# A change to a kernel

A Trainium2 kernel in raw Bass. Each change is traced through the code before it is run; then its result is given, and at the end why.

## The inputs

The reference program's inputs, by name, type and shape:

~~~text
x: float32 [8, 512, 256]
ctx_1024: float32 [8, 1601, 256]
L0_xattn_Wq: float32 [256, 256]
L0_xattn_bq: float32 [256]
L0_xattn_Wk: float32 [256, 256]
L0_xattn_bk: float32 [256]
L0_xattn_Wv: float32 [256, 256]
L0_xattn_bv: float32 [256]
L0_xattn_Wo: float32 [256, 256]
L0_xattn_bo: float32 [256]
L0_ffn_wq: float32 [256, 256]
L0_ffn_wk: float32 [256, 256]
L0_ffn_wv: float32 [256, 256]
L0_ffn_wo: float32 [256, 256]
L0_ffn_w_router: float32 [256, 8]
L0_ffn_wg: float32 [8, 256, 704]
L0_ffn_wu: float32 [8, 256, 704]
L0_ffn_wd: float32 [8, 704, 256]
L0_ffn_g1: float32 [256]
L0_ffn_g2: float32 [256]
~~~

## The kernel

This version passes the check below. Parts that the changes do not touch are left out, as marked.

~~~python
import concourse.bass as bass
from concourse import mybir
from contextlib import ExitStack
F32 = mybir.dt.float32
BF16 = mybir.dt.bfloat16
I32 = mybir.dt.int32
U32 = mybir.dt.uint32
ALU = mybir.AluOpType
ACT = mybir.ActivationFunctionType
AX = mybir.AxisListType
P = 128
DIM = 256
KC = DIM // P
HEADS = 16
HD = DIM // HEADS
GH = 4
GROUPS = HEADS // GH
GR = GH * HD
SEQ = 512
QT = SEQ // P
# ... lines 21 to 28 left out
MASKED = -1e30
# ... lines 30 to 33 left out
PAIRS = len(K_PARTS)
SROWS = PAIRS * HD
MROWS = SROWS + 3
# ... lines 37 to 40 left out
    def sb(self, name, shape, dt=F32, side="left"):
        return self.stack.enter_context(self.nc.sbuf_tensor(self.stage + name, shape, dt, side=side))
    def ps(self, name, shape, dt=F32):
        return self.stack.enter_context(self.nc.psum_tensor(self.stage + name, shape, dt))
    def sem(self, name):
        self.sems.append(self.stack.enter_context(self.nc.semaphore(self.stage + name)))
        return self.sems[-1]
# ... lines 48 to 51 left out
def prepare_weights(nc, w, keep):
    with ExitStack() as stack:
# ... lines 54 to 64 left out
        with nc.Block() as block:
# ... lines 66 to 110 left out
            def _(dve):
# ... lines 112 to 125 left out
                for n in ("ident", "mask_q", "before"):
# ... lines 127 to 146 left out
class Norms:
# ... lines 148 to 167 left out
    def mean_square(self, nc, dve, rows):
# ... lines 169 to 172 left out
        return nc.vector.tensor_tensor(self.ms[:, :], self.square[:, :], self.mv2[:, :, 1], ALU.add)
# ... lines 174 to 181 left out
def project_inputs(nc, ctx_in, x_in, k_parts, v_rows, q_parts, keep, batches, packs):
# ... lines 183 to 199 left out
    def steps(eng, body, ahead=1):
        with_next(eng, batches // 2, N, lambda now, later: body(Step(now), later and Step(later)), ahead)
    with ExitStack() as stack:
# ... lines 203 to 232 left out
        with nc.Block() as block:
            @block.sync
            def _(sp):
# ... lines 236 to 247 left out
                def step(st, later):
                    if later and st.tokens:
                        sp.wait_ge(norm_ready, st.row + 1)
                        load(later)
                    elif later:
                        sp.wait_ge(turned, st.n + 1)
                        load(later)
# ... lines 255 to 268 left out
                def step_and_packs(st, later):
                    step(st, later)
                    if later is None and not st.tokens:
# ... lines 272 to 284 left out
            def _(pe):
# ... lines 286 to 298 left out
                def step(st, later):
                    if later:
                        turn(later)
# ... lines 302 to 320 left out
            def _(dve):
# ... lines 322 to 340 left out
                def take_v(st):
                    dve.wait_ge(v_done, st.chunk + 1)
                    dve.wait_ge(v_sent[st.item % 2], (st.row * (CHUNKS // 2) + st.item // 2 + 1) * VSENT)
                    for t, m in st.tiles():
                        last = nc.vector.tensor_tensor(vb[st.item % 2][0:m, t, :], ps_v[0:m, t, :], keep["bv"][0:m, :],
                                                       ALU.add)
                    last.then_inc(v_ready, 1)
                def step(st, later):
                    if later:
                        copy(later)
# ... lines 351 to 363 left out
            def _(act):
                act.sem_inc(high_ready, 1)
                def step(st, later):
# ... lines 367 to 381 left out
            def _(pool):
                pool.sem_inc(low_ready, 2)
                packs.set_early_ones(pool)
                def step(st, later):
# ... lines 386 to 395 left out
class Unit:
    def __init__(self, i, r):
# ... lines 398 to 403 left out
        self.odd = r % 2
        self.buf = r % BUFS
# ... lines 406 to 409 left out
class Packs:
    def __init__(self, nc, stack, q_parts, k_parts, v_rows, kv, causal):
        self.nc, self.kv, self.causal = nc, kv, causal
        self.q_parts, self.k_parts, self.v_rows = q_parts, k_parts, v_rows
        self.p = Prog(nc, stack, "att_self_" if causal else "att_cross_")
        self.vbufs = 4 if causal else 2
        self.kp, self.qp = [], []
        for _ in range(BUFS if causal else BUFS - 1):
            self.add_pack(self.p)
        self.va = [self.p.sb(f"v_tiles{i}", [P, -(-kv // P), GH, VW]) for i in range(self.vbufs)]
        self.ones_set = self.p.sem("ones_set")
        self.kq_in = [self.p.sem(f"kq_in{i}") for i in range(BUFS)]
        self.v_in = [self.p.sem(f"v_in{i}") for i in range(self.vbufs)]
    def add_pack(self, p):
        i = len(self.kp)
        self.kp.append(p.sb(f"k_pack{i}", [P, GH, self.kv], BF16))
        self.qp.append(p.sb(f"q_pack{i}", [P, GH, SEQ], BF16))
    def vbuf(self, v):
        return v.r % self.vbufs
    def set_ones(self, pool, first, end):
        for kp in self.kp[first:end]:
            self.nc.gpsimd.memset(kp[SROWS:MROWS, :, :], 1.0).then_inc(self.ones_set, 1)
    def set_early_ones(self, pool):
        early = len(self.kp)
        self.set_ones(pool, 0, early)
        pool.wait_ge(self.ones_set, early)
        for va in self.va:
            self.nc.gpsimd.memset(va[:, :, :, HD + 1:VW], 0.0).then_inc(self.ones_set, 1)
            self.nc.gpsimd.memset(va[:, :, :, HD:HD + 1], 1.0).then_inc(self.ones_set, 1)
        pool.wait_ge(self.ones_set, early + 2 * self.vbufs)
    def load_kq(self, eng, v):
        for r in range(PAIRS):
            eng.dma_start(self.kp[v.buf][r * HD:(r + 1) * HD, :, :],
                         self.k_parts[v.batch, K_PARTS[r], :, :].rearrange("(d h) n -> d h n", d=HD)[:, v.heads, :],
                         max_dma_last_dim=self.kv * 2).then_inc(self.kq_in[v.buf], 16)
            eng.dma_start(self.qp[v.buf][r * HD:(r + 1) * HD, :, :],
                         self.q_parts[v.batch, Q_PARTS[r], :, :].rearrange("(d h) n -> d h n", d=HD)[:, v.heads, :],
                         max_dma_last_dim=SEQ * 2).then_inc(self.kq_in[v.buf], 16)
    def load_v(self, eng, v):
        for j in range(GH):
            src = self.v_rows[v.batch, :, v.columns.start + j * HD:v.columns.start + (j + 1) * HD]
            if self.kv >= P:
                eng.dma_start(self.va[self.vbuf(v)][:, 0:self.kv // P, j, 0:HD],
                             src[0:self.kv // P * P, :].rearrange("(t p) v -> p t v", p=P))\
                  .then_inc(self.v_in[self.vbuf(v)], 16)
            if self.kv % P:
                eng.dma_start(self.va[self.vbuf(v)][0:self.kv % P, self.kv // P, j, 0:HD], src[self.kv // P * P:self.kv, :])\
                  .then_inc(self.v_in[self.vbuf(v)], 16)
def attention(nc, packs, out_rows, kv, causal, keep, units, beside=None):
    tiles = [(t, min(P, kv - t * P)) for t in range(-(-kv // P))]
    NT = len(tiles)
    STEPS = NT * GH
    RING = 8
    LAG = 5
    VBUFS = packs.vbufs
    if causal:
        pieces = [(j, q, 0, 0, (q + 1) * P) for j in range(GH) for q in range(QT)]
        PIECES = 1
    else:
        PIECES = 4
        span = -(-kv // PIECES)
        starts = [min(i * (kv // PIECES), kv - span) for i in range(PIECES)]
        pieces = [(j, q, i, starts[i], span) for j in range(GH) for q in range(QT) for i in range(PIECES)]
    SBUFS = 4
    NP = len(pieces)
    SLOTS = NP + 1
    TAIL = 15
    KT = 3 if causal else 6
    step_of = [STEPS - TAIL + (k - NP) * STEPS / NP for k in range(NP)]
    EARLY = sum(s < 0 for s in step_of)
    assert EARLY > KT and (units - 4) % 4 == 0
    with ExitStack() as stack:
        p = Prog(nc, stack, packs.p.stage)
        late = BUFS - len(packs.kp)
        for _ in range(late):
            packs.add_pack(p)
        kp, qp, va = packs.kp, packs.qp, packs.va
        pr = p.sb("probs", [P, RING, SEQ])
        nmax = [p.sb(f"neg_max{i}", [P, GH * QT, PIECES]) for i in range(2)]
        nm = p.sb("neg_max_merged", [P, GH * QT])
        nm_rest = p.sb("neg_max_rest", [P, GH * QT])
# ... lines 491 to 496 stand in the diff
        ones_set, kq_in, v_in = packs.ones_set, packs.kq_in, packs.v_in
        m_rows_in = p.sem("m_rows_in")
        st_done = p.sem("st_done")
        exp_done = p.sem("exp_done")
        cut_done = p.sem("cut_done")
        pv_done = p.sem("pv_done")
        s_done = p.sem("s_done")
        s_read = p.sem("s_read")
        m_merged = p.sem("m_merged")
        m_step = p.sem("m_step")
        m_split = p.sem("m_split")
        m_read = p.sem("m_read")
        pool_turn = p.sem("pool_turn")
        o_read = p.sem("o_read")
        o_sent = [p.sem(f"o_sent{i}") for i in range(2)]
        KQ = 16 * 2 * PAIRS
        VLOADS = 16 * GH * ((1 if kv >= P else 0) + (1 if kv % P else 0))
        bank_of_step = [s % 3 for s in range(STEPS - 1)] + [1]
        assert STEPS % 3 == 1
        def bank_age(s):
            return next(d for d in range(1, 6) if bank_of_step[(s - d) % STEPS] == bank_of_step[s])
        def turn(v, k):
            return v.n * SLOTS + (k + (k >= KT) - 1)
        def bank_of(v, k):
            return (v.r * SLOTS + k + (k >= KT) - 1) % SBUFS
        def bank_of_max(v, last):
            return ((v.r + 1) * SLOTS - 1 + (0 if last else KT)) % SBUFS
        def in_order(u, after):
            out = []
            if after >= 1:
                out += [(step_of[k], "piece", u.next(1), k) for k in range(EARLY, NP)]
                out.append((step_of[NP - 1], "split", u.next(1), 0))
                if after >= 2:
                    out += [(step_of[k] + STEPS, "piece", u.next(2), k) for k in range(KT)]
                out.append((step_of[KT] + STEPS, "turn", u.next(1), int(after < 2)))
                if after >= 2:
                    out += [(step_of[k] + STEPS, "piece", u.next(2), k) for k in range(KT, EARLY)]
            return out
        def before_all():
            u0 = Unit(0, 0)
            out = [(0, "piece0", u0, k) for k in range(NP)] + [(0, "split", u0, 0)]
            out += [(0, "piece", u0.next(1), k) for k in range(KT)] + [(0, "turn", u0, 0)]
            return out + [(0, "piece", u0.next(1), k) for k in range(KT, EARLY)]
        with nc.Block() as block:
            @block.sync
            def _(sp):
                def send_out(v):
                    sp.wait_ge(o_read, v.n + 2)
                    sp.dma_start(out_rows[v.n, :, :], ob[v.odd][:, :]).then_inc(o_sent[v.odd], 16)
                def next_values(u, after, before):
                    if after >= VBUFS - 1:
                        if before:
                            sp.wait_ge(pv_done, u.n * STEPS + RING)
                        packs.load_v(sp, u.next(VBUFS - 1))
                def unit(u, after, before=True):
                    if not causal:
                        next_values(u, after, before)
                    if after >= 3:
                        if before:
                            sp.wait_ge(st_done, u.n * STEPS + RING)
                        packs.load_kq(sp, u.next(3))
                    if causal:
                        next_values(u, after, before)
                    if before:
                        send_out(u.next(-1))
                for k in range(2):
                    sp.sem_inc(o_sent[k], 16)
                for r in range(1, 3):
                    packs.load_kq(sp, Unit(0, r))
                for r in range(VBUFS - 1):
                    packs.load_v(sp, Unit(0, r))
                unit(Unit(0, 0), units - 1, False)
                for i in range(units // 4 - 1):
                    for r in range(1, 5):
                        unit(Unit(i, r), 3)
                for r in range(1, 4):
                    unit(Unit(units // 4 - 1, r), 3 - r)
                send_out(Unit(units // 4 - 1, 3))
                for k in range(2):
                    sp.wait_ge(o_sent[k], 16 * (units // 2 + 1))
            @block.tensor
            def _(pe):
                pe.sem_inc(st_done, RING)
                pe.sem_inc(pv_done, RING)
                def maxima(what, v, k):
                    if what in ("piece", "piece0"):
                        j, q, _, s, w = pieces[k]
                        bank = bank_of(v, k) if what == "piece" else k % SBUFS
                        if k == 0:
                            pe.wait_ge(kq_in[v.buf], v.loads(BUFS) * KQ)
                        if what == "piece" and k == KT + SBUFS - 1:
                            pe.wait_ge(m_read, v.n)
                        else:
# ... lines 590 to 599 stand in the diff
                        pe.wait_ge(m_split, v.n + 1)
                        nc.tensor.transpose(ps_s[bank_of_max(v, k)][:, 0:P // 2].bitcast(BF16),
                                            nm_parts[:, :, :].rearrange("p a q -> p (a q)"), keep["ident_b"][:, :])\
                          .then_inc(s_done, 1)
                def scores(u, s):
                    t, j = s // GH, s % GH
                    rows = tiles[t][1]
                    q0 = t * P if causal else 0
                    pe.wait_ge(exp_done, u.n * STEPS + s - bank_age(s) + 4)
                    mm = nc.tensor.matmul(ps_st[bank_of_step[s]][0:rows, q0:SEQ], kp[u.buf][0:MROWS, j, t * P:t * P + rows],
                                          qp[u.buf][0:MROWS, j, q0:SEQ], start=True, stop=True)
                    mm.then_inc(st_done, 1)
                def products(u, t):
                    rows = tiles[t][1]
                    q0 = t * P if causal else 0
                    if t == 0:
                        pe.wait_ge(v_in[packs.vbuf(u)], u.loads(VBUFS) * VLOADS)
                        pe.wait_ge(o_read, u.n + 1)
                    if causal:
                        pe.wait_ge(cut_done, u.n * STEPS + (t + 1) * GH)
                    else:
                        pe.wait_ge(exp_done, u.n * STEPS + t * GH + GH - 1 + 4)
                    for j in range(GH):
                        nc.tensor.matmul(ps_o[j * VW:(j + 1) * VW, q0:SEQ],
                                         va[packs.vbuf(u)][0:rows, t, j, :],
                                         pr[0:rows, (u.odd * STEPS + t * GH + j) % RING, q0:SEQ],
                                         start=(t == 0), stop=(t == NT - 1)).then_inc(pv_done, 1)
                def unit(u, after, before=True):
                    todo = in_order(u, after)
                    pe.wait_ge(m_rows_in, (u.n + 1) * 16 + 1)
                    for s in range(STEPS):
                        scores(u, s)
                        while todo and todo[0][0] < s + 0.5:
                            maxima(*todo.pop(0)[1:])
                        if s % GH == GH - 1:
                            if s >= GH:
                                products(u, s // GH - 1)
                            elif before:
                                products(u.next(-1), NT - 1)
                        while todo and (todo[0][0] < s + 1 or s == STEPS - 1):
                            maxima(*todo.pop(0)[1:])
                for event in before_all():
                    maxima(*event[1:])
                pe.wait_ge(ones_set, BUFS + 2 * VBUFS + 1)
                unit(Unit(0, 0), units - 1, False)
                for i in range(units // 4 - 1):
                    for r in range(1, 5):
                        unit(Unit(i, r), 3)
                for r in range(1, 4):
                    unit(Unit(units // 4 - 1, r), 3 - r)
                products(Unit(units // 4 - 1, 3), NT - 1)
            @block.vector
            def _(dve):
# ... lines 653 to 658 stand in the diff
                        nc.vector.tensor_reduce(nm[:, :], nmax[v.odd][:, :, :], AX.X, ALU.min).then_inc(m_merged, 1)
                    if what not in ("piece", "piece0"):
                        return
# ... lines 662 to 669 stand in the diff
                for event in before_all():
                    maxima(*event[1:])
                unit(Unit(0, 0), units - 1)
                for i in range(units // 4 - 1):
                    for r in range(1, 5):
                        unit(Unit(i, r), 3)
                for r in range(1, 4):
                    unit(Unit(units // 4 - 1, r), 3 - r)
            @block.gpsimd
            def _(pool):
                nc.gpsimd.memset(nm_parts[:, 3:, :], 0.0).then_inc(ones_set, 1)
                pool.wait_ge(ones_set, BUFS - late + 2 * VBUFS + 1)
                packs.set_ones(pool, BUFS - late, BUFS)
                pool.wait_ge(ones_set, BUFS + 2 * VBUFS + 1)
                LINKS = 3
                def split(v):
                    done = [0]
                    def link(ins):
                        done[0] += 1
                        ins.then_inc(m_step, 1)
                        pool.wait_ge(m_step, v.n * LINKS + done[0])
                    if PIECES > 1:
                        pool.wait_ge(m_merged, v.n + 1)
                        full = nm[:, :]
                    else:
                        pool.wait_ge(s_read, (v.n + 1) * NP + SBUFS)
                        full = nmax[v.odd][:, :, 0]
                    pool.sem_inc(pool_turn, 1)
                    link(nc.gpsimd.tensor_copy(nm_parts[:, 0, :], full))
                    link(nc.gpsimd.tensor_tensor(nm_rest[:, :], full, nm_parts[:, 0, :], ALU.subtract))
                    pool.sem_inc(pool_turn, 1)
                    link(nc.gpsimd.tensor_copy(nm_parts[:, 1, :], nm_rest[:, :]))
                    nc.gpsimd.tensor_tensor(nm_parts[:, 2, :], nm_rest[:, :], nm_parts[:, 1, :], ALU.subtract)\
                      .then_inc(m_split, 1)
                def cut_later(u, s):
                    q0 = s // GH * P
                    pool.wait_ge(exp_done, u.n * STEPS + s + 4)
                    pool.sem_inc(pool_turn, 1)
                    diagonal = pr[:, (u.odd * STEPS + s) % RING, q0:q0 + P]
                    nc.gpsimd.affine_select(out=diagonal, in_=diagonal, pattern=[[1, P]], base=0, channel_multiplier=-1,
                                            compare_op=ALU.is_ge, fill=0.0).then_inc(cut_done, 1)
                def unit(u, after):
                    for s in range(STEPS):
                        cut_later(u, s)
                        if s == 0 and after >= 1:
                            split(u.next(1))
                    if beside:
                        beside[1](pool, u.i + u.r // 4, u.r % 4)
                if causal:
                    split(Unit(0, 0))
                    unit(Unit(0, 0), units - 1)
                    for i in range(units // 4 - 1):
                        for r in range(1, 5):
                            unit(Unit(i, r), 3)
                    for r in range(1, 4):
                        unit(Unit(units // 4 - 1, r), 3 - r)
                else:
                    for i in range(units // 4):
                        for r in range(4):
                            split(Unit(i, r))
            @block.scalar
            def _(act):
                act.sem_inc(exp_done, 3)
                act.sem_inc(o_read, 1)
                act.sem_inc(m_rows_in, 1)
                assert 2 * STEPS % RING == 0
                def exponential(u, s):
                    t = s // GH
                    rows = tiles[t][1]
                    q0 = t * P if causal else 0
                    act.wait_ge(st_done, u.n * STEPS + s + 1 + RING)
                    act.wait_ge(pv_done, u.n * STEPS + s + 1)
                    nc.scalar.activation(pr[0:rows, (u.odd * STEPS + s) % RING, q0:SEQ],
                                         ps_st[bank_of_step[s]][0:rows, q0:SEQ], ACT.Exp).then_inc(exp_done, 1)
                def copy_max(v, last):
                    act.wait_ge(s_done, (v.n + 1) * SLOTS + (0 if last else KT))
                    act.wait_ge(m_rows_in, v.n * 16 + 1)
                    nc.scalar.copy(nm_rows[:, :], ps_s[bank_of_max(v, last)][0:3 * GH * QT, 0:P // 2]
                                   .bitcast(BF16)).then_inc(m_read, 1)
                def send_max(v):
                    act.wait_ge(m_read, v.n + 1)
                    act.dma_start(qp[v.buf][SROWS:MROWS, :, :].rearrange("a j n -> a (j n)"), nm_rows[:, :])\
                       .then_inc(m_rows_in, 16)
                def take_out(u):
                    act.wait_ge(pv_done, (u.n + 1) * STEPS + RING)
                    act.wait_ge(o_sent[u.odd], u.loads(2) * 16)
                    nc.scalar.copy(ob[u.odd][:, :], ps_o[:, :]).then_inc(o_read, 1)
# ... lines 757 to 808 left out
def project_self(nc, x_in, out_rows, inverse, x1_rows, h0_rows, q_parts, k_parts, v_rows, keep, batches, packs):
    with ExitStack() as stack:
# ... lines 811 to 861 left out
        with nc.Block() as block:
# ... lines 863 to 946 left out
            def _(dve):
# ... lines 948 to 953 left out
                def residual(b):
# ... lines 955 to 959 left out
                    nc.vector.tensor_tensor(x1[:, :, :], ps_o[:, :, :], xb[:, :, :], ALU.add).then_inc(x1_ready, 1)
# ... lines 961 to 1046 left out
            def _(pool):
# ... lines 1048 to 1050 left out
                def add_bias(b):
                    pool.wait_ge(x_came, (b + 1) * 16)
                    pool.wait_ge(x1_ready, b + 1)
                    for t in range(QT):
                        last = nc.gpsimd.tensor_tensor(xb[:, t, :], x[:, t, :], keep["bo"][:, :], ALU.add)
                    last.then_inc(xb_ready, 1)
                def add_rotated(w, b):
                    pool.wait_ge(rope_read, b * 2 + w + 3)
                    pool.wait_ge(rest_ready[w], b + 1)
                    nc.gpsimd.tensor_tensor(full[w][:, :, :], t1[w][:, :, :], t2[w][:, :, :], ALU.add)\
# ... lines 1061 to 1074 left out
def finish_self(nc, out_rows, x1_rows, h0_rows, y_rows, hn_rows, keep, batches):
# ... lines 1076 to 1078 left out
    with ExitStack() as stack:
# ... lines 1080 to 1121 left out
        with nc.Block() as block:
# ... lines 1123 to 1190 left out
            def _(dve):
# ... lines 1192 to 1202 left out
                def residual(b):
                    dve.wait_ge(o_done, b + 1)
                    dve.wait_ge(rows_in[b % 2], (b // 2 + 1) * 32)
                    nc.vector.tensor_tensor(h0[b % 2][:, :, :], ps_o[:, :, :], h0[b % 2][:, :, :], ALU.add)\
# ... lines 1207 to 1243 left out
            def _(pool):
                def add(b):
# ... lines 1246 to 1248 left out
                    nc.gpsimd.tensor_tensor(y[b % 2][:, :, :], x1[b % 2][:, :, :], h0[b % 2][:, :, :], ALU.add)\
# ... lines 1250 to 1258 left out
                unrolled(batches, ((0, add), (0, weigh)))
        p.clear()
def route(nc, wd, sums, keep, tokens):
# ... lines 1262 to 1267 left out
    with ExitStack() as stack:
# ... lines 1269 to 1274 left out
        row = p.sb("row_max", [P, T])
# ... lines 1276 to 1317 left out
        with nc.Block() as block:
            @block.vector
            def _(dve):
# ... lines 1321 to 1323 left out
                def reduce(out, a, op):
                    nc.vector.tensor_reduce(out, a, AX.X, op)
# ... lines 1326 to 1331 left out
                reduce(row[:, :], probs[:, :, :], ALU.add)
# ... lines 1333 to 1335 left out
                for k, pick in enumerate((first, second)):
# ... lines 1337 to 1341 left out
                    if k == 0:
                        nc.vector.scalar_tensor_tensor(out=probs[:, :, :], in0=pick[:, :, :], scalar=-2.0,
                                                       in1=probs[:, :, :], op0=ALU.mult, op1=ALU.add)
                        dve.drain()
                nc.vector.tensor_tensor(chosen[:, :, :], first[:, :, :], second[:, :, :], ALU.add)\
                  .then_inc(chosen_ready, 1)
                tt(row[:, :], top[0][:, :], top[1][:, :], ALU.add)
# ... lines 1349 to 1356 left out
                while step < T:
                    a, b = run[src], run[1 - src]
                    nc.vector.tensor_copy(b[:, 0:step, :], a[:, 0:step, :])
                    tt(b[:, step:T, :], a[:, step:T, :], a[:, 0:T - step, :], ALU.add)
# ... lines 1361 to 1365 left out
                reduce(used[:, :], compare[:, :, 0:n], ALU.add)
                tt(pairs[:, :, :], used[:, :].unsqueeze(1).broadcast_to([P, E, E]),
                   keep["lt8"][:, :].rearrange("p (a b) -> p a b", b=E), ALU.mult)
                reduce(begin[:, :], pairs[:, :, :], ALU.add)
                tt(end[:, :], begin[:, :], used[:, :], ALU.add)
                tt(tile_cmp[:, 0:TILES, :], over_e(keep["iota_tile"][:, 0:TILES], TILES),
                   end[:, :].unsqueeze(1).broadcast_to([P, TILES, E]), ALU.is_ge)
                reduce(tile_f[:, 0:TILES], tile_cmp[:, 0:TILES, :], ALU.add)
                nc.vector.tensor_scalar(expert[:, 0:TILES], tile_f[:, 0:TILES], E - 1.0, None, ALU.min)
                tt(place[:, :, :], total[:, :, :], ps_total[:, :, :], ALU.subtract)
                tt(place[:, :, :], place[:, :, :], ps_rank[:, :, :], ALU.add)
                nc.vector.scalar_tensor_tensor(out=place[:, :, :], in0=begin[:, :].unsqueeze(1).broadcast_to([P, T, E]),
                                               scalar=float(P), in1=place[:, :, :], op0=ALU.mult, op1=ALU.add)
                dve.drain()
                for k, pick in enumerate((first, second)):
                    tt(work[:, :, :], pick[:, :, :], place[:, :, :], ALU.mult)
                    reduce(slot_f[:, k, :], work[:, :, :], ALU.add)
# ... lines 1383 to 1405 left out
                nc.vector.tensor_scalar(token_f[:, :], ps_slots[:, 0, :], -1.0, 0.0, ALU.add, ALU.max)
# ... lines 1407 to 1409 left out
                tt(target_f[:, :], target_f[:, :], token_f[:, :], ALU.add)
# ... lines 1411 to 1461 left out
def experts(nc, hn_rows, sums, out, keep, tiles, tokens):
# ... lines 1463 to 1465 left out
    with ExitStack() as stack:
# ... lines 1467 to 1515 left out
        with nc.Block() as block:
# ... lines 1517 to 1526 left out
            def _(pool):
# ... lines 1528 to 1538 left out
                def add_up(t, first=False):
# ... lines 1540 to 1547 left out
                    pool.indirect_dma_start(out=sums, in_=y[t.par][:, :], in_offset=None, compute_op=ALU.add,
# ... lines 1549 to 1684 left out
CONSTANTS = (("ident", P), ("mask_q", P), ("before", P), ("cos_q", SEQ), ("sin_q", SEQ),
# ... lines 1686 to 1688 left out
def shape_constants():
    import numpy as np
    i = np.arange(P)
    later = (i[None, :] > i[:, None]).astype(np.float32) * np.float32(MASKED)
# ... lines 1693 to 1698 left out
    out = {
        "ident": np.eye(P, dtype=np.float32),
        "mask_q": later,
# ... lines 1702 to 1725 left out
def build(nc, a, out, batches=8):
# ... lines 1727 to 1743 left out
    with ExitStack() as stack:
        p = Prog(nc, stack, "top_")
        keep = {n: p.sb(f"keep_{n}", [P, KC, DIM]) for n in KEEP_SHAPES}
# ... lines 1747 to 1754 left out
        for n in ("ident", "mask_q", "before"):
# ... lines 1756 to 1799 left out
~~~

## The check

Each version is built for the chip and then run in the instruction-level simulator with its race detector on. The run must end, and the outputs must be finite and agree with the reference within bounds. A version can fail by a data race, a semaphore race, a deadlock, NaN or inf, wrong values, a read of memory that it has not written, or a refusal by the build. The simulator fills memory that was never written with NaN and refuses most reads of bytes that still belong to an earlier tile.

## Change 1, to the kernel above

~~~diff
--- before.py
+++ after.py
@@ -491,6 +491,9 @@
         nm_parts = p.sb("neg_max_parts", [P, P // (GH * QT), GH * QT], BF16)
         nm_rows = p.sb("neg_max_rows", [3 * GH * QT, P], BF16)
         ob = [p.sb(f"out_buf{i}", [P, SEQ]) for i in range(2)]
+        if causal:
+            later_set = p.sem("later_set")
+            later = p.sb("later_keys", [P, SEQ])
         ps_s = [p.ps(f"ps_s{i}", [P, SEQ]) for i in range(SBUFS)]
         ps_st = [p.ps(f"ps_st{i}", [P, SEQ]) for i in range(3)]
         ps_o = p.ps("ps_o", [P, SEQ])
@@ -590,10 +593,7 @@
                             turned_between = what == "piece" and KT <= k < KT + SBUFS - 1
                             pe.wait_ge(s_read, v.n * NP + (k + 1 + turned_between))
                         mm = nc.tensor.matmul(ps_s[bank][:, 0:w], qp[v.buf][0:SROWS, j, q * P:(q + 1) * P],
-                                              kp[v.buf][0:SROWS, j, s:s + w], start=True, stop=not causal)
-                        if causal:
-                            mm = nc.tensor.matmul(ps_s[bank][:, w - P:w], keep["ident_b"][:, :],
-                                                  keep["mask_q_b"][:, :], start=False, stop=True)
+                                              kp[v.buf][0:SROWS, j, s:s + w], start=True, stop=True)
                         mm.then_inc(s_done, 1)
                     elif what == "turn":
                         pe.wait_ge(s_read, (v.n + 1) * NP + (1 if k else KT + 1))
@@ -653,6 +653,10 @@
                 dve.sem_inc(s_read, SBUFS)
                 if beside and beside[0]:
                     beside[0](dve)
+                if causal:
+                    nc.vector.memset(later[:, 0:SEQ - P], 0.0).then_inc(later_set, 1)
+                    nc.vector.tensor_copy(later[:, SEQ - P:SEQ], keep["mask_q"]).then_inc(later_set, 1)
+                    dve.wait_ge(later_set, 2)
                 def maxima(what, v, k):
                     if what == "split" and PIECES > 1:
                         dve.wait_ge(s_read, (v.n + 1) * NP + SBUFS)
@@ -662,8 +666,12 @@
                     j, q, i, _, w = pieces[k]
                     at, bank = (turn(v, k), bank_of(v, k)) if what == "piece" else (k, k % SBUFS)
                     dve.wait_ge(s_done, at + 1)
-                    nc.vector.tensor_reduce(nmax[v.odd][:, j * QT + q, i:i + 1], ps_s[bank][:, 0:w], AX.X, ALU.max,
-                                            negate=True).then_inc(s_read, 1)
+                    to = nmax[v.odd][:, j * QT + q, i:i + 1]
+                    if causal:
+                        nc.vector.tensor_tensor_reduce(ps_s[bank][:, 0:w], ps_s[bank][:, 0:w], later[:, SEQ - w:SEQ],
+                                                       -1.0, 3.0e38, ALU.add, ALU.min, to).then_inc(s_read, 1)
+                    else:
+                        nc.vector.tensor_reduce(to, ps_s[bank][:, 0:w], AX.X, ALU.max, negate=True).then_inc(s_read, 1)
                 def unit(u, after):
                     for event in in_order(u, after):
                         maxima(*event[1:])
~~~

### Trace

1. The diff, hunk by hunk.
 - Hunk 1: for `causal` only, adds semaphore `later_set` and SBUF tensor `later`, [128, 512] fp32, 2048 bytes per partition.
 - Hunk 2: in PE `maxima`, the score matmul into `ps_s[bank]` always has `stop=True`. The second matmul, which read `ident_b` and `mask_q_b`, is gone.
 - Hunk 3: at the start of the DVE stream, for `causal`, a memset of `later[:, 0:384]`, a copy of `keep["mask_q"]` into `later[:, 384:512]`, and a wait on `later_set`.
 - Hunk 4: in DVE `maxima`, `tensor_tensor_reduce` replaces `tensor_reduce` for `causal`. It reads `ps_s[bank][:, 0:w]` and `later[:, SEQ - w:SEQ]`, writes `ps_s[bank][:, 0:w]` and accumulates into a column of `nmax`.

2. Hunk 1, names and space. The local `later` does not hide a name used elsewhere in the printed body of `attention`; `late` is a different name. The `step(st, later)` parameters belong to other functions. `p.sem` appends to the program's list as for every other semaphore. Growth is 2 KiB; the total cannot be formed because the beside and keep allocations are left out.

3. Hunk 2, the accumulation group. Before, the group was `start=True, stop=False` on columns 0:w, then `start=False, stop=True` on w-P:w. Now it is one matmul that starts and stops. For k=0, q=0, w=128; for k=3, q=3, w=512, one full bank of 2048 bytes. `mm` is still defined and `mm.then_inc(s_done, 1)` still gives one increment per piece, so `turn(v, k) + 1` and the `SLOTS` count do not move. The removed matmul carried no wait of its own.

4. Does the start flag still protect the bank now that DVE writes it? By the Trainium skill's PSUM page, VectorE writes neither set nor clear the written-bits, and a matmul with `first_mm` clears them and overwrites. Every score matmul has `start=True`, so masked negated values left by DVE are never added to. The transpose into `ps_s[bank_of_max(v, k)]` overwrites as well.

5. Hunk 3, ordering on DVE. The memset writes columns 0:384 and the copy writes 384:512; they are disjoint. Each increments `later_set` by 1, both on the same engine, and `dve.wait_ge(later_set, 2)` needs both. The first reader of `later` is in `before_all()`, issued after that wait. Only DVE reads `later`, so no other engine needs an order. The read-after-write hazard on one engine closes on this wait.

6. Who writes `keep["mask_q"]`, and is the bare operand legal? The printed lines show `"mask_q"` in `CONSTANTS` with width `P`, in `shape_constants`, and in two loops over `("ident", "mask_q", "before")`. The line that places it in `keep` is left out, as is the type of the entry: tensor or access pattern. Other constants, `keep["lt8"]` and `keep["iota_tile"]`, are reached through `keep` in `route`, so constants do live there in fp32. Whether a bare entry without `[:, :]` is accepted cannot be settled from the printed lines. If the entry is present, its [128, 128] fp32 shape matches `later[:, 384:512]`, and its writer is an earlier stage. This stays as the residual risk of a build refusal.

7. Hunk 4, mask geometry. For q=0, w=128, the slice is `later[:, 384:512]`: only the mask. For q=1, w=256, it is 256:512: 128 zeros, then the mask. For q=3 it is 0:512: 384 zeros, then the mask. The removed matmul added the mask to columns w-P:w, the same place. Is a transpose lost? The old form was identity.T @ mask, which is the mask itself, row = query. `qp` as stationary also puts queries on rows. `later = (i[None, :] > i[:, None])` masks keys after the query, so the direction agrees.

8. Arithmetic. The printed operands are scale -1.0, starting value 3.0e38, `ALU.add`, `ALU.min`. Read as scaling the elementwise sum before the reduction, this gives min over -(s + mask) = -max(s + mask), which is what `negate=True` with `ALU.max` gave. Masked elements become about 1e30, below 3.0e38 and inside fp32, and never the minimum because the diagonal is unmasked. Adding 0.0 leaves s unchanged. The fp32 mask against the bf16 one differs only in a value never selected. The Trainium skill does not say the argument order of this builder; eight positional arguments fit out, two inputs, scale, start, two operations and accumulator.

9. Operand rules. One tensor input is in PSUM and one in SBUF, so the limit of one PSUM tensor input is kept. The PSUM output is fp32, a 4-byte write. All operands start at partition 0. In-place use has equal access patterns for input and output, so no shifted overlap arises.

10. Does the new DVE write to `ps_s[bank]` race with PE or ACT? The DVE waits `s_done >= at + 1` first, so the matmul has finished. The next matmul in that bank waits `s_read`: for a middle piece of `v.n=0`, k=8, the printed count is `v.n * NP + (k + 1 + turned_between)` = 9 (k+1=9, beyond the turned window 3..6). The initial `SBUFS`=4 plus five reads reach 9, meaning pieces 0 to 4 are read. Banks: k=8 uses (8+1-1)%4=0; piece 4 uses (4+1-1)%4=0. So exactly the previous occupant is covered.

11. Inside the window: k=4 waits for 6, so pieces 0 and 1 are read; its bank 0 was held by piece 1 ((1-1)%4=0). k=6 takes the `m_read` path, since KT+SBUFS-1=6; its bank 2 is that of `bank_of_max(v, last=0)`, (17-1+3)%4=3 for the unit v.r=0, while pieces of the next unit r=1 use (17+6+1-1)%4=3. With the right r the banks agree: the previous occupant there is the transpose, read by ACT.

12. The transpose itself: it waits `s_read >= (v.n + 1) * NP + KT + 1` = 20 at v.n=0 with `k`=0, which is 16 reads of pieces plus 4 initial. All sixteen pieces of the current unit are read. With three next-unit pieces issued (`after >= 2`), the branch `k`=0 means reads 17 to 20 minus the 4 initial: pieces 0..15. Its bank 3 was last held by piece 15, (15+1-1)%4=3, so its DVE write has finished too.

13. `nmax` columns. For causal, `to` is `nmax[v.odd][:, j * QT + q, 0:1]`, [128, 1]. The increment sits on the instruction that writes both the bank and `to`, and Pool's `split` still waits `s_read >= (v.n + 1) * NP + SBUFS`. Sixteen columns, all written before that count. No increment is lost or doubled, so no cycle is added.

14. Weighing. Order, counts, banks and values all close. The riskiest new access is the in-place PSUM write, closed by `pe.wait_ge(s_read, v.n * NP + (k + 1 + turned_between))`. What remains open is the bare `keep["mask_q"]`, whose definition is left out, with a build refusal as the alternative. The forecast is a pass.

Verdict before the run: it passes the check (chance of passing: 70 in 100).

### Result

The version passed the check. It also gave the right result on a Trainium2 chip.

## Why change 1 passed

A near version failed with a data race:

~~~text
RaceCondition: Single-core race (core 0)
WRITE(att_self_unused) without proper synchronization with prior op WRITE(att_self_unused) which is DVE instruction #2598, but this WRITE is only synchronized with DVE instructions through #2597.
[cut]
~~~

From that version to this one:

~~~diff
--- before.py
+++ after.py
@@ -495,5 +495,4 @@
             later_set = p.sem("later_set")
             later = p.sb("later_keys", [P, SEQ])
-            unused = p.sb("unused", [P, SEQ], BF16)
         ps_s = [p.ps(f"ps_s{i}", [P, SEQ]) for i in range(SBUFS)]
         ps_st = [p.ps(f"ps_st{i}", [P, SEQ]) for i in range(3)]
@@ -670,5 +669,5 @@
                     to = nmax[v.odd][:, j * QT + q, i:i + 1]
                     if causal:
-                        nc.vector.tensor_tensor_reduce(unused[:, 0:w], ps_s[bank][:, 0:w], later[:, SEQ - w:SEQ],
+                        nc.vector.tensor_tensor_reduce(ps_s[bank][:, 0:w], ps_s[bank][:, 0:w], later[:, SEQ - w:SEQ],
                                                        -1.0, 3.0e38, ALU.add, ALU.min, to).then_inc(s_read, 1)
                     else:
~~~

The riskiest point is the full-size elementwise output of `tensor_tensor_reduce`, a write the old `tensor_reduce` did not make. This version sends it back into `ps_s[bank]`, a ring of four banks already handed over by semaphores. DVE waits `dve.wait_ge(s_done, at + 1)`. PE may refill the bank only after `pe.wait_ge(s_read, ...)`, or after `m_read` where a transpose came between. For first-unit piece 8, in bank 0, PE waits for 9: the initial 4 plus five reads, through piece 4, the bank's previous occupant. The later DVE write to that bank waits for piece 8's matmul, so it is ordered behind the earlier write.

The near version sent every output to one scratch, `unused[:, 0:w]`. `s_done` for the next piece can arrive without the previous DVE instruction having completed, because PE fills other banks ahead. The message reports a WRITE to `att_self_unused` synchronized only through DVE #2597 while the prior WRITE is #2598; likely these are consecutive executions of this instruction.

The rule comes from the message: DVE writes to the same bytes need synchronization. `start=True` makes the next matmul overwrite DVE's values, by the Trainium skill's PSUM page.

The trace in hindsight. The forecast was right. Step 10 decided it, with step 4 on the overwrite.

Step 10's "beyond the turned window 3..6" is false: `KT <= k < KT + SBUFS - 1` gives 3 to 5. Its bank expression is also not the one `v.n=0` uses: that unit runs `piece0`, where `k % SBUFS` gives 0 as well.

Step 11's "its bank 2 is that of `bank_of_max`" is false: `bank_of_max` gives 19 % 4 = 3, and piece 6 at r=1 gives 23 % 4 = 3. Its "k=4 waits for 6" leaves out `v.n * NP`: the turned window applies only to `piece`, from unit 1 on, while k=4 of unit 0 waits for 5.

Step 12 repeats step 10's bank expression for piece 15 of unit 0, where `k % SBUFS` gives 3 as well. Its "reads 17 to 20 minus the 4 initial" is misstated: the count of 20 less the initial 4 is sixteen reads, pieces 0 to 15.

Steps 6 and 8 rested on the left-out `keep["mask_q"]` and a guessed argument order; the result settles that the build accepts the entry and that values agree.

To carry over. When a reduction is replaced by a fused instruction that also writes its elementwise result, check what orders successive writes to that output. A buffer already handed round by semaphores can carry it; a single scratch written again with no wait or explicit drain between does not pass the race detector.
